# A change to a kernel

A Trainium2 kernel in raw Bass. Each change is traced through the code before it is run; then its result is given, and at the end why.

## The inputs

The reference program's inputs, by name, type and shape:

~~~text
x: float32 [6250, 128]
src: int32 [206250]
dst: int32 [206250]
edge_attr_48: float32 [206250, 48]
L0_gnn_w_self: float32 [128, 128]
L0_gnn_w_neigh: float32 [128, 128]
L0_gnn_b_neigh: float32 [128]
L1_gnn_Wl: float32 [128, 128]
L1_gnn_bl: float32 [128]
L1_gnn_Wr: float32 [128, 128]
L1_gnn_gn_weight: float32 [128]
L1_gnn_gn_bias: float32 [128]
L1_gnn_mean_scale: float32 [128]
L2_gnn_W: float32 [3, 128, 128]
L2_gnn_att_src: float32 [3, 4, 32]
L2_gnn_att_dst: float32 [3, 4, 32]
L2_gnn_bias: float32 [3, 128]
L3_gnn_u: float32 [64, 16]
L3_gnn_W1: float32 [288, 256]
L3_gnn_b1: float32 [256]
L3_gnn_W2: float32 [256, 128]
L3_gnn_b2: float32 [128]
~~~

## The kernel

This version passes the check below. Parts that the changes do not touch are left out, as marked.

~~~python
from collections import namedtuple
from contextlib import ExitStack
import concourse.bass as bass
from concourse import mybir
P = 128
D = 128
HEADS = 4
HC = D // HEADS
HW = HC + 1
AW = HEADS * HW
ROW = AW + HEADS
LAYERS = 3
# ... lines 13 to 15 left out
ROUND = 8
GROUP = 32
TG = 7
SD_W = 2 * P + 4
EPS = 1e-5
SLOPE = 0.2
PARTS = 3
LEAD = 8
BATCH = 4
# ... lines 25 to 31 left out
CELL_GROUP = 128 // SUB
# ... lines 33 to 39 left out
I32 = mybir.dt.int32
BF16 = mybir.dt.bfloat16
ALU = mybir.AluOpType
ACT = mybir.ActivationFunctionType
# ... lines 44 to 49 stand in the diff
    tiles = -(-nodes // (P * TG)) * TG
    chunks = -(-edges // P)
    slots = -(-(chunks + tiles - 1) // (2 * GROUP)) * 2 * GROUP
    blocks = slots // P if slots % P == 0 else slots // P + 1
# ... lines 54 to 56 left out
def build_graph_network(nc, g, a, out):
    NT, NS, NB, NR, NG = g.tiles, g.slots, g.blocks, g.rows, g.groups
    NTG = NT // TG
    KB = g.cell_blocks
    CG = KB * P // CELL_GROUP
    PER_BLOCK = P // CELL_GROUP
    CELLS = NT * SUB
    BW = CELLS * CELL_GROUP
    FREE = 1
    STEPS = GROUP // BATCH + 1
# ... lines 67 to 72 stand in the diff
    dst_rows = nc.dram_tensor("dst_rows", [NR + GROUP, P], BF16).ap()
    slot_masks = nc.dram_tensor("slot_masks", [3, NR + GROUP], F32).ap()
    segment_flags = nc.dram_tensor("segment_flags", [2, NR * P], BF16).ap()
    x_saved = nc.dram_tensor("x_saved", [NT * P, D], F32).ap()
    edge_stats = nc.dram_tensor("edge_stats", [NR * P, 2 * EA], F32).ap()
    with ExitStack() as ctx:
        def sb(name, shape, dt=F32):
            return ctx.enter_context(nc.sbuf_tensor(name, shape, dt))
        def sem(name):
            return ctx.enter_context(nc.semaphore(name))
        def sems(stage, names):
            return namedtuple(stage, names)(*[sem(f"{stage}_{n}") for n in names.split()])
        ctx.enter_context(nc.allow_non_contiguous_dma(reason="tables of indices, a few KB"))
# ... lines 86 to 92 stand in the diff
            taken[0] += size
            return arena[:, taken[0] - size:taken[0]]
        x_mem = sb("x_mem", [P, max(NT * D, P * KB + 2 * CELL_GROUP)])
        X = x_mem[:, 0:NT * D].rearrange("p (t d) -> p t d", d=D)
        H = carve(NT * ROW).rearrange("p (t w) -> p t w", w=ROW)
        acc = sb("acc", [P, NT * ROW])
        dst_local = sb("dst_local", [P, NR + 2 * GROUP])
        src_of = sb("src_of", [P, NR + 2 * GROUP])
        last_edge = sb("last_edge", [P, NR + 2 * GROUP], BF16)
# ... lines 102 to 108 stand in the diff
        node_stat = sb("node_stat", [P, 6, NT])
        degree, inv_degree, has_edge, no_edge_far, real_node, rows_before = (
            node_stat[:, k, :] for k in range(6))
        last_row = sb("last_row", [P, NT], I32)
# ... lines 113 to 119 left out
        acc_at = sb("acc_at", [1, CG + 4], I32)
# ... lines 121 to 127 left out
        w_att = sb("w_att", [D, LAYERS, D + 2 * HEADS])
        att_vec = sb("att_vec", [D, LAYERS, 2 * HEADS])
# ... lines 130 to 133 left out
        att_bias = sb("att_bias", [P, LAYERS, D])
# ... lines 135 to 137 left out
        WEIGHTS = 2 * LAYERS * HEADS + 18 + LAYERS
        GW = TG * D
        scratch_mem = carve(SCRATCH)
# ... lines 141 to 148 left out
        cat = over(6 * GW, P, TG, 3 * EA)
        ln_stats = sb("ln_stats", [P, TG, 6])
        ln_mean_var = sb("ln_mean_var", [P, TG, 2])
        ln_root = sb("ln_root", [P, 2, TG])
# ... lines 153 to 158 stand in the diff
        ea_sum = x_mem[0:2 * EA, 3 * SCAN:4 * SCAN]
        ea_flag = x_mem[0:2 * EA, 4 * SCAN:6 * SCAN].bitcast(BF16).rearrange("p (b m e) -> p b m e", b=2, m=2)
        ea_out = x_mem[:, 6 * SCAN:6 * SCAN + 4 * SCAN_CHUNKS * 2 * EA].rearrange(
            "p (b s c w) -> p b s c w", b=2, s=2, c=SCAN_CHUNKS)
        ea_now = bank[0:2 * EA, 0, 0:SCAN]
        half_of = sb("half_of", [2, 2 * EA], BF16)
        bound = sb("bound", [P, 2], I32)
# ... lines 166 to 183 left out
        big = gathered[:, :, :].rearrange("p a b -> p (a b)")
        at = 2 * NB * P
        sd_row = big[:, at:at + NB * SD_W].bitcast(I32).rearrange("p (k c) -> p k c", k=NB)
        dst_row = big[:, at + NB * SD_W:at + NB * (SD_W + P + 1)].rearrange("p (k c) -> p k c", k=NB)
        def part(n):
            return big[:, n * NB * P:(n + 1) * NB * P]
        src_now, edge_now, edge_before = (part(n).bitcast(I32).rearrange("p (k c) -> p k c", k=NB) for n in (2, 3, 4))
        edge_cmp = part(1).bitcast(I32).rearrange("p (k c) -> p k c", k=NB)
        sel = part(0)[:, 0:4 * P].rearrange("p (r q) -> p r q", r=4)
        pick_f = pick[:, :, :].rearrange("p a b -> p (a b)")
# ... lines 194 to 198 left out
        half = NB * (P + 1) + P
        dst_bf = scratch_mem[:, half:half + NB * P // 2].bitcast(BF16).rearrange("p (k c) -> p k c", k=NB)
        dst_tail = scratch_mem[0:GROUP, half + NB * P // 2:half + (NB + 1) * P // 2].bitcast(BF16)
        tile_cols = over(half + (NB + 1) * P // 2, P, NB, 33)
        w_turned = over(4 * GW, P, LAYERS, P)
        cell_now = [acc_f[:, n * NB * P:(n + 1) * NB * P].bitcast(I32).rearrange("p (k c) -> p k c", k=NB)
# ... lines 205 to 208 left out
        for home in (acc, dst_local, src_of):
            n = min(KB - first, (NT * ROW if home is acc else NR) // (2 * P))
# ... lines 211 to 221 left out
        Hp = carve(NT * PW // 2 + NT * PW % 2).bitcast(BF16)[:, 0:NT * PW].rearrange("p (t w) -> p t w", w=PW)
        cell_mem = [carve(BW // 2).bitcast(BF16) for _ in range(BUFS)]
        hot_src = carve(RING * P // 2).bitcast(BF16).rearrange("p (r e t) -> p r e t", e=P, t=PAIR)
        hot_cell = carve(RING * CELLS // 2).bitcast(BF16).rearrange("p (r e t) -> p r e t", e=CELLS, t=PAIR)
        place = carve(2 * P)
        folded = carve(D + 2)
        assert taken[0] <= ARENA
        masks_row = scratch_mem[0:1, 0:3 * (NR + GROUP)].rearrange("p (m n) -> p m n", m=3)
        line_a, line_b, line_c, line_d = (acc[0:1, n * NR:(n + 1) * NR] for n in range(4))
# ... lines 231 to 234 left out
        EARLY = GROUP * ROW // D
# ... lines 236 to 242 left out
        iota_nodes = sb("iota_nodes", [P, NT], I32)
# ... lines 244 to 248 left out
        win = over(4 * GW + LAYERS * P, P, 4, PER_BLOCK * KB).rearrange("p n (r k) -> p n r k", r=PER_BLOCK)
        chunk_idx = sb("chunk_idx", [P, SLOTS], I32)
        int_tmp = sb("int_tmp", [P, 2, NB], I32)
        win_i = over(4 * GW + LAYERS * P + 4 * PER_BLOCK * KB, P, PER_BLOCK * KB).bitcast(I32)
        sub_at = sb("sub_at", [P, 5])
        iota_i = over(GW, P, KEYS).bitcast(I32)
        quad = over(GW + 4 * P, P, P + 1)
        quad_i = over(GW + 6 * P - 16, P, P + 1).bitcast(I32)
        line_i = over(2 * GW + P, P, KEYS).bitcast(I32)
        iota_s = sb("iota_s", [P, 1 + KB], I32)
        acc_t = acc[:, :].rearrange("p (t w) -> p t w", w=ROW)
# ... lines 260 to 269 left out
        pre = sems("pre", "x_loaded weights_loaded tables_loaded zeroed iota merged kept prefixed spread cells_made "
                          "cells_stored dst_kept dst_stored indexed cells_gathered rows_gathered keyed turned_c copied_c "
# ... lines 272 to 274 left out
        d0 = sems("d0", "begun made cells kept moved0 moved1 moved2 moved3 summed folded joined added keyed")
        d1 = sems("d1", "summed folded joined added")
        tick = sem("pool_tick")
        pe_tick = sem("tensor_tick")
        dve_tick = sem("vector_tick")
        act_tick = sem("scalar_tick")
        table_stored = sem("table_stored")
# ... lines 282 to 284 left out
        n2 = sems("n2", "scaled turned copied product gelu joined gathered_sums colsum centred squares "
                        "summed colvar colroot norm_ready x_done")
        n3 = sems("n3", "scored weights weighed own_ready summed joined elu next turned copied hidden relu "
                        "product added stats_gathered stored")
        st = sems("stats", "x_kept loaded0 loaded1 placed scanned turned copied stored0 stored1 carried "
                           "carry_spread bound_loaded joined x_back")
# ... lines 291 to 296 stand in the diff
        UNITS = CELL_GROUP // UNIT
        BLOCKS_AT_ONCE = BUFS // PER_BLOCK
        assert CB * BUFS == CG and NT % (UNITS - 1) == 0
        SECOND = NT // (UNITS - 1)
# ... lines 301 to 303 left out
        RNG = GROUP // ROUND
        BACK_AT, SCALE_AT, ENDS_AT, CROSS_AT = 0, P, GROUP * PARTS * HEADS, GROUP * PARTS * HEADS + 2 * GROUP
        def region(k):
            return bank[:, 4 + k % (2 * BATCH) // 2, k % 2 * ROW:(k % 2 + 1) * ROW]
        SCANS = NR // (2 * SCAN_CHUNKS)
        SCANS_PER_GROUP = SCANS // (STATS_LAYERS * NG)
        assert SCANS_PER_GROUP * STATS_LAYERS * NG == SCANS and SCANS_PER_GROUP == 2
# ... lines 311 to 316 stand in the diff
                for step, by in steps:
                    if not isinstance(i, int) or 0 <= i + by < NTG:
                        step(i + by)
            ahead = max(by for _, by in steps)
# ... lines 321 to 328 left out
        def _(sp):
            sp.dma_start(edge_now, a["dst_line"][1:1 + NR * P].rearrange("(k q e) -> q k e", q=P, e=P)
# ... lines 331 to 335 left out
            sp.dma_start(edge_before, a["dst_line"][0:NR * P].rearrange("(k q e) -> q k e", q=P, e=P)
# ... lines 337 to 341 left out
            for n in range(LAYERS):
# ... lines 343 to 365 left out
            for n in range(LAYERS):
                sp.dma_start(att_bias[:, n, :], a["att_bias"][n, :].unsqueeze(0).to_broadcast([P, D])
                             ).then_inc(pre.weights_loaded, 16)
                weights += 1
            assert weights == WEIGHTS
# ... lines 371 to 376 stand in the diff
                             ).then_inc(pre.flags_stored, 16)
            sp.wait_ge(pre.changes, 1)
            sp.dma_start(change_rows.rearrange("(k q) e -> q k e", q=P), change
                         ).then_inc(pre.changes_stored, 16)
            sp.wait_ge(pre.dst_kept, 1)
            sp.dma_start(dst_rows[0:NR, :].rearrange("(k q) e -> q k e", q=P), dst_bf).then_inc(pre.dst_stored, 16)
            sp.dma_start(dst_rows[NR:NR + GROUP, :], dst_tail).then_inc(pre.dst_stored, 16)
# ... lines 384 to 391 left out
            def scan_loads(n, group, q):
                r = n * (NG * 2) + group * 2 + q
                sp.wait_ge(st.scanned, r - 1 + FREE)
                sp.dma_start(ea_in[:, q, :], a["edge_attr"][:, bass.ds(r * SCAN, SCAN)]).then_inc(st_loaded[q], 16)
                for half in range(2):
                    sp.dma_start(ea_flag[half * EA:(half + 1) * EA, q, :, :],
                                 segment_flags[:, bass.ds(half * EH + r * SCAN, SCAN)].unsqueeze(0)
# ... lines 399 to 410 left out
            with sp.Fori(0, CB - 1) as it:
                for f in range(BUFS):
                    sp.wait_ge(d1.summed, it * BUFS + f + 1)
                    sp.dma_start(cell_mem[f], cells_of(it * BUFS + f + BUFS)).then_inc(cells_moved[f], 16)
            with sp.Fori(0, NTG) as i:
                sp.wait_ge(tab.rows, 0 * NTG + i + 1 + FREE)
                sp.wait_ge(tab.parts, 0 * NTG + i + 1 + FREE)
# ... lines 418 to 424 stand in the diff
            def load_flags(slot, b):
                for view, col in ((start_flag, 0), (end_flag, 1)):
                    sp.dma_start(view[:, b, :].rearrange("s (h e) -> s h e", h=HEADS),
                                 change_rows[bass.ds(slot, GROUP), col:col + P].unsqueeze(1)
                                 .to_broadcast([GROUP, HEADS, P])).then_inc(att_flags[b], 16)
# ... lines 430 to 435 stand in the diff
            sp.wait_ge(pre.flags_stored, 32)
            for n in range(LAYERS):
                load_dst(0)
                for b in range(2):
                    load_flags(b * GROUP, b)
                if n < STATS_LAYERS:
                    for q in range(2):
# ... lines 443 to 455 stand in the diff
                if n < STATS_LAYERS:
                    for q in range(2):
                        scan_loads(n, NG - 1, q)
                if n < LAYERS - 1:
# ... lines 460 to 464 left out
            sp.wait_ge(att.summed, (LAYERS * NG + 1) * NBATCH)
            sp.dma_start(X_LAST[:, 0:EARLY, :], x_kept[:, 0:EARLY, :]).then_inc(st.x_back, 16)
            sp.wait_ge(att.summed, (LAYERS * NG + 2) * NBATCH)
# ... lines 468 to 474 left out
        def _(pool):
# ... lines 476 to 482 left out
            for k in range(KB):
                pool.indirect_dma_start(cell_row(k), None, edge_cells,
                                        bass.IndirectOffsetOnAxis(chunk_idx[:, k:k + 1], 0)
                                        ).then_inc(pre.cells_gathered, 16)
            pool.wait_ge(pre.edge_flags, 1)
            for k in range(NB):
                pool.indirect_dma_start(sd_row[:, k, :], None, a["chunks"],
                                        bass.IndirectOffsetOnAxis(chunk_idx[:, KB + k:KB + k + 1], 0)
                                        ).then_inc(pre.rows_gathered, 16)
            def own_rows(eng, n, i):
                eng.tensor_tensor(xc[:, :, :].rearrange("p t (h c) -> p t h c", h=HEADS),
                                  H[:, bass.ds(i * TG, TG), 0:AW].rearrange("p t (h c) -> p t h c",
# ... lines 495 to 506 left out
            def node_stats(i):
                for t in range(i * TG, (i + 1) * TG):
                    pool.indirect_dma_start(node_stats_in[:, t, :], None, edge_stats,
                                            bass.IndirectOffsetOnAxis(last_row[:, t:t + 1], 0)
# ... lines 511 to 536 left out
                pool.tensor_tensor(x_group, x_group, out_group, ALU.add).then_inc(n2.x_done, 1)
            for n in range(LAYERS):
                pool.wait_ge(table_stored, (n + 1) * 16 * NTG)
                if n == 0:
# ... lines 541 to 554 stand in the diff
                        pool.sem_inc(n3.summed, FREE)
                    pool.wait_ge(n3.weighed, n + 1)
                    if n == STATS_LAYERS - 1:
                        for i in range(NTG):
                            pool.wait_ge(n3.summed, n * NTG + i + FREE)
# ... lines 560 to 566 left out
                    else:
                        with pool.Fori(0, NTG) as i:
                            pool.wait_ge(n3.summed, n * NTG + i + FREE)
# ... lines 570 to 572 left out
        def _(act):
# ... lines 574 to 585 left out
            def scan_place(n, group, q):
                r = n * (NG * 2) + group * 2 + q
                act.wait_ge(st_loaded[q], 48 * (n * NG + 1) + group * 48)
# ... lines 589 to 596 left out
            def table_out(k, i):
                act.wait_ge(tab.product, k * NTG + i + 1)
                act.sem_inc(act_tick, 1)
                nc.scalar.copy(H[:, bass.ds(i * TG, TG), 0:AW].rearrange("p t (h c) -> p t h c",
# ... lines 601 to 620 left out
            nc.scalar.copy(dst_local[:, 0:NR], rows_a[:, 0:NR]).then_inc(pre.copied_a, 1)
            nc.scalar.copy(src_of[:, 0:NR], rows_b[:, 0:NR]).then_inc(pre.copied_a, 1)
# ... lines 623 to 635 left out
            def scan_copy(n, group, q, m):
                r = n * (NG * 2) + group * 2 + q
                act.wait_ge(st.turned, r * 2 + m + 1 + 2 * FREE)
                if m == 0:
                    act.wait_ge(st_stored[q], 32 * (n * NG + FREE) + group * 32)
# ... lines 641 to 643 left out
                if m == 1:
                    act.wait_ge(st.copied, r * 2 + 2 + 2 * FREE)
                    act.sem_inc(act_tick, 1)
                    for half in range(2):
                        act.dma_start(edge_stats.rearrange("(c e) w -> e c w", e=P)[
                            :, bass.ds(half * (NR // 2) + r * SCAN_CHUNKS, SCAN_CHUNKS), :],
                            ea_out[:, q, half, :, :]).then_inc(st_stored[q], 16)
# ... lines 651 to 664 left out
            act.sem_inc(n2.summed, FREE)
            with act.Fori(0, NTG) as i:
                act.wait_ge(n2.centred, i + 1)
                act.wait_ge(n2.summed, i + FREE)
# ... lines 669 to 679 left out
            def act_picks(where, slot):
                for k in range(ROUND):
                    nc.scalar.activation(pick_dist[:, k, :], col_index[:, :], ACT.Abs, scale=-1.0,
                                         bias=dst_local[:, bass.ds(slot + k, 1)])
                act.drain()
                nc.scalar.activation(pick[:, where:where + ROUND, :], pick_dist[:, :, :], ACT.Relu, scale=-1.0,
# ... lines 686 to 696 left out
            for n in range(LAYERS):
                for b in range(2):
                    nc.scalar.copy(staged_idx[:, b * GROUP:(b + 1) * GROUP],
                                   src_of[:, b * GROUP:(b + 1) * GROUP]).then_inc(att.staged, 1)
                if n == 0:
                    for stored in st_stored:
                        act.sem_inc(stored, 32 * FREE)
# ... lines 704 to 710 stand in the diff
                    act.wait_ge(att.shifted, head + 1)
                    nc.scalar.activation(prob, score[:, :, :], ACT.Exp).then_inc(att.prob, 1)
                    act.wait_ge(att.scale_rows, head + 1)
                    nc.scalar.activation(old_scale[:, :], bank[:, 3, SCALE_AT:SCALE_AT + HEADS], ACT.Exp
                                         ).then_inc(att.scale, 1)
                def act_group(it, b, head, ahead):
# ... lines 717 to 719 left out
                    for q in range(RNG):
# ... lines 721 to 726 left out
                        if head and q == 3:
                            act_exps(n * NG + g + 1, 1 - b)
                        if head:
                            act.wait_ge(att.summed, (n * NG + g + 2) * NBATCH + (q + 1) * (ROUND // BATCH))
                            act_picks(q * ROUND, it * (2 * GROUP) + (b + 1) * GROUP + q * ROUND)
                        if ahead and q < 2:
                            build_pick_t(n * NG + g + 3, q)
# ... lines 734 to 736 left out
                for part_no in range(2):
                    build_pick_t(n * NG + 1, part_no)
                for part_no in range(2):
                    build_pick_t(n * NG + 2, part_no)
                stage(0, 0, 0)
                act_exps(n * NG, 0)
                for it in range(PAIRS - 1):
                    for b in range(2):
                        act_group(it, b, True, True)
                act_group(PAIRS - 1, 0, True, False)
                act_group(PAIRS - 1, 1, False, False)
# ... lines 748 to 751 left out
                def exp_min(i):
                    act.wait_ge(n3.summed, n * NTG + i + 1 + FREE)
# ... lines 754 to 758 left out
                if n < LAYERS - 1:
# ... lines 760 to 782 left out
        def _(pe):
# ... lines 784 to 799 left out
            for n in range(LAYERS):
                pe.transpose(bank[:, n, 0:P], w_att[:, n, 0:D], ident[:, :]).then_inc(pre.w_made, 1)
            pe.wait_ge(pre.w_kept, 1)
            for n in range(LAYERS):
# ... lines 804 to 843 left out
            second_stage(BUFS - 1, 0, range(NT), 3 * D + 1).then_inc(d0.summed, 1)
# ... lines 845 to 847 left out
            with pe.Fori(0, CB) as it:
                for f in range(BUFS):
                    for u in range(UNITS):
# ... lines 851 to 863 left out
                        if u == UNITS - 1:
                            mm.then_inc(d0.summed, 1)
# ... lines 866 to 871 left out
            second_stage(BUFS - 1, 1, range(NT), 3 * D + 1).then_inc(d0.summed, 1)
# ... lines 873 to 890 left out
            def two_products(s, i, taken, w_own, w_mean, bias):
                pe.wait_ge(s.copied, 2 * i + 2)
                pe.wait_ge(taken, i + FREE)
                for t in range(TG):
                    pe.matmul(cols(4, t), tr_a[:, t, :], w_own, start=True, stop=False)
                    mm = pe.matmul(cols(4, t), tr_b[:, t, :], w_mean, start=False, stop=bias is None)
                    if bias is not None:
# ... lines 898 to 912 left out
            with pe.Fori(0, CB) as it:
                for f in range(BUFS):
# ... lines 915 to 920 left out
                    second_stage(f, f % 2, range(NT // 2, NT), 3 * D).then_inc(d1.summed, 1)
# ... lines 922 to 961 left out
            for n in range(LAYERS):
                def score_quarter(j, slot):
                    _, at = nc.values_load_multi_w_load_instructions(
                        offsets[32:33, bass.ds(slot + 4 * j, 4)], engines=[PE_E], min_val=0,
                        max_val=(NT - 1) * PARTS * HEADS, skip_runtime_bounds_check_because=BOUNDED)
                    for k in range(4 * j, 4 * j + 4):
                        mm = pe.matmul(bank[:, 2, k * PARTS * HEADS:(k + 1) * PARTS * HEADS], pick_t[:, k, :],
                                       dst_parts[:, bass.ds(at[k % 4], PARTS * HEADS)], start=True, stop=True)
                    if j == QG - 1:
                        mm.then_inc(att.dst_scored, 1)
                def scan_turn(n, group, q, m):
                    r = n * (NG * 2) + group * 2 + q
# ... lines 974 to 990 left out
                def turn_scores(head):
                    pe.wait_ge(att.scored, head + 1)
# ... lines 993 to 995 left out
                def turn_ends(head):
                    pe.wait_ge(att.firsts, head + 1)
# ... lines 998 to 1002 left out
                def turn_crossings(head):
                    pe.wait_ge(att.crossed, head + 1)
# ... lines 1005 to 1008 left out
                def turn_maxima(head):
                    pe.wait_ge(att.maxima, head + 1)
# ... lines 1011 to 1015 left out
                def spread_scale(head):
                    pe.wait_ge(att.picked, head * RNG + 1)
                    pe.wait_ge(att.used, head + 1)
                    pe.matmul(bank[:, 3, SCALE_AT:SCALE_AT + HEADS], pick[0:1, 0, :], log_scale[:, :],
                              start=True, stop=True).then_inc(att.scale_rows, 1)
                def score_some(first, last, slot, turned):
                    for j in range(first, last):
# ... lines 1023 to 1035 stand in the diff
                    g = it * 2 + b
# ... lines 1037 to 1043 stand in the diff
                            turn_ends(G + 1)
                        if head and m == 4:
                            turn_crossings(G + 1)
                        if head and m == 5:
                            turn_maxima(G + 1)
                        if n < STATS_LAYERS and m in (4, 5):
                            scan_turn(n, g, 0, m - 4)
                        if ahead and m == 5:
                            score_some(0, 2, slot, (G + 2) * 2)
                        if ahead and m == 6:
                            score_some(2, 5, slot, (G + 2) * 2)
                    if head:
                        spread_scale(G + 1)
                    if n < STATS_LAYERS:
                        scan_turn(n, g, 1, 0)
                    if ahead:
                        score_some(5, QG, slot, (G + 2) * 2)
                    if n < STATS_LAYERS:
                        scan_turn(n, g, 1, 1)
                score_some(0, QG, 0, n * NG * 2)
                turn_scores(n * NG)
                turn_ends(n * NG)
                turn_crossings(n * NG)
                turn_maxima(n * NG)
                score_some(0, QG, GROUP, (n * NG + 1) * 2)
                spread_scale(n * NG)
                for it in range(PAIRS - 1):
                    for b in range(2):
                        pe_group(it, b, True, True)
                pe_group(PAIRS - 1, 0, True, False)
                pe_group(PAIRS - 1, 1, False, False)
                if n < LAYERS - 1:
                    table_rows(n3.elu, n * NTG + FREE, n + 1, n + 1)
            pe.sem_inc(n3.added, FREE)
            with pe.Fori(0, NTG) as i:
# ... lines 1079 to 1093 left out
                half = TG * P // 2
                for m in range(2):
                    for c in range(2):
                        for part_no, (rows, tr) in enumerate(((P, tr_a), (2 * EA, tr_b), (EA, tr_c))):
                            mm = pe.matmul(bank[:, 6 * (1 - m) + c, 0:half],
                                           w1[0:rows, part_no, m * P:(m + 1) * P],
                                           tr[0:rows, :, :].rearrange("p t n -> p (t n)")[:, c * half:(c + 1) * half],
# ... lines 1101 to 1109 left out
        def _(dve):
# ... lines 1111 to 1213 left out
            dve.tensor_scalar(acc_at[:, 3:3 + CG].rearrange("p (k r) -> p r k", r=PER_BLOCK), win[0:1, 2, :, :], float(ROW), None,
# ... lines 1215 to 1256 left out
            dve.wait_ge(pre.w_made, LAYERS)
            dve.tensor_copy(w_turned[:, :, :], bank[:, 0:LAYERS, 0:P]).then_inc(pre.w_kept, 1)
            dve.wait_ge(pre.w_made, 2 * LAYERS + 2)
            dve.tensor_copy(w_att[:, :, D:D + 2 * HEADS], bank[:, 4:4 + LAYERS, 0:2 * HEADS])
# ... lines 1261 to 1263 left out
            dve.wait_ge(pre.rows_gathered, 16 * NB)
            dve.wait_ge(pre.cells_stored, 16)
            dve.tensor_copy(src_row, sd_row[:, :, 0:P])
            dve.tensor_copy(dst_row, sd_row[:, :, P:2 * P + 1])
# ... lines 1268 to 1285 left out
            dve.memset(dst_local[:, NR:], -1.0)
            dve.memset(src_of[:, NR:], 0.0)
            dve.memset(last_edge[:, NR:], 0.0)
            dve.memset(offsets[:, :], 0)
            then()
            dve.wait_ge(pre.turned, 4 * NB)
            dve.tensor_copy(last_edge[:, 0:NR], rows_a[:, 0:NR]).then_inc(pre.copied_b, 1)
            dve.tensor_scalar(offsets[0:1, 0:NR], rows_b[0:1, 0:NR], float(ROW), None, ALU.mult)
# ... lines 1294 to 1300 stand in the diff
            dve.memset(cell_mem[BUFS - 1], 0.0)
            dve.memset(place[:, :], 0.0)
            dve.memset(folded[:, :], 0.0).then_inc(d0.begun, 1)
            then()
            def put_sum(group, joined, added, width):
                _, at = nc.values_load_multi_w_load_instructions(
                    acc_at[0:1, bass.ds(group, 1)], engines=[DVE_E], min_val=0, max_val=(NT - 2) * ROW,
                    skip_runtime_bounds_check_because=BOUNDED)
                dve.wait_ge(joined[0], joined[1])
                dve.wait_ge(added[0], added[1])
                rows = acc[:, bass.ds(at[0], 2 * ROW)].rearrange("p (t w) -> p t w", t=2)[:, :, 0:width]
                dve.tensor_tensor(rows, rows, bank[:, 6, :].rearrange("p (t w) -> p t w", t=2)[:, :, 0:width], ALU.add
                                  ).then_inc(added[0], 1)
            def fold(group, b, summed, width):
                dve.tensor_scalar(place[:, :], col256[:, :], rel_node[:, bass.ds(group, 1)], None, ALU.is_equal)
                dve.wait_ge(summed[0], summed[1])
# ... lines 1317 to 1324 left out
            with dve.Fori(0, CB) as it:
                for f in range(BUFS):
                    group = it * BUFS + f
                    block, at = f // PER_BLOCK, f % PER_BLOCK * CELL_GROUP
                    dve.tensor_copy(now[:, f % 2, :, :],
                                    key_lo[:, bass.ds(it * (2 * P * BLOCKS_AT_ONCE), 2 * P * BLOCKS_AT_ONCE)].rearrange(
                                        "p (k x s) -> p k x s", k=BLOCKS_AT_ONCE, x=2)[:, block, :, at:at + CELL_GROUP])
                    then()
                    for u in range(UNITS):
# ... lines 1334 to 1345 left out
                        if u == 4:
                            fold(group, f % 2, (d0.summed, group + 1), D + 1).then_inc(d0.folded, 1)
            then()
            dve.sem_inc(d0.keyed, 1)
            for k in range(3):
                put_sum(CG + k, (d0.joined, CG + 1 + k), (d0.added, CG + 1 + k), D + 1)
                if k < 2:
                    fold(CG + k, k, (d0.summed, CG + 1 + k), D + 1).then_inc(d0.folded, 1)
# ... lines 1354 to 1356 left out
            def scan_edges(n, group, q):
                r = n * (NG * 2) + group * 2 + q
# ... lines 1359 to 1440 left out
            dve.tensor_copy(line_c, rows_a[0:1, 0:NR])
            dve.tensor_copy(line_d, rows_b[0:1, 0:NR])
            then()
            dve.tensor_tensor(line_a[:, 1:NR], line_c[:, 1:NR], line_d[:, 0:NR - 1], ALU.is_equal)
            dve.tensor_tensor(line_b[:, 0:NR], line_c, line_d, ALU.is_equal)
            then()
            dve.tensor_tensor(line_c, line_a[:, 0:NR], line_b[:, 0:NR], ALU.mult)
            dve.tensor_tensor(line_d[:, 0:NR - 1], line_a[:, 1:NR], line_b[:, 0:NR - 1], ALU.mult)
            then()
            dve.tensor_scalar(masks_row[:, 0, 0:NR], line_a[:, 0:NR], 1.0, -FAR, ALU.subtract, ALU.mult)
            dve.tensor_scalar(masks_row[:, 1, 0:NR], line_c, 1.0, -FAR, ALU.subtract, ALU.mult)
            dve.tensor_scalar(masks_row[:, 2, 0:NR - 1], line_d[:, 0:NR - 1], 1.0, -FAR, ALU.subtract, ALU.mult
# ... lines 1453 to 1460 left out
            with dve.Fori(0, CB) as it:
                for f in range(BUFS):
                    group = it * BUFS + f
                    put_sum(group + 2, (d1.joined, group + 1), (d1.added, group + 1), D)
                    fold(group + 2, f % 2, (d1.summed, group + 1), D).then_inc(d1.folded, 1)
# ... lines 1466 to 1505 left out
            if NTG > 2:
                with dve.Fori(0, NTG - 2) as i:
                    centre(i + 1).then_inc(n2.centred, 1)
                    sum_squares(i).then_inc(n2.summed, 1)
# ... lines 1510 to 1513 left out
            for i in range(max(NTG - 2, 0), NTG):
                then()
                sums = sum_squares(i)
                sums.then_inc(n2.summed if i < NTG - 1 else n2.gathered_sums, 1)
# ... lines 1518 to 1525 left out
            def table_parts(k, i):
# ... lines 1527 to 1531 left out
                dve.tensor_copy(H[:, bass.ds(i * TG, TG), AW:ROW], scores[:, :, 0:HEADS])
                dve.tensor_copy(H[:, bass.ds(i * TG, TG), 0:AW].rearrange(
# ... lines 1534 to 1557 left out
            edp = bank[:, 2, 0:GROUP * PARTS * HEADS].rearrange("p (s m h) -> p h s m", m=PARTS, h=HEADS)
            back = bank[:, 3, BACK_AT:BACK_AT + P].rearrange("p (h s) -> p h s", h=HEADS)
            grp = bank[0:GROUP, 3, :]
            for n in range(LAYERS):
                if n:
# ... lines 1563 to 1579 stand in the diff
                                             ).then_inc(att.scored, 1)
                def first_scans(head, b, use):
                    dve.wait_ge(att_flags[b], 48 * (n * PAIRS + 1) + use * 48)
                    dve.wait_ge(att.score_rows, head + 1)
# ... lines 1584 to 1586 left out
                def carries(head, b):
                    dve.wait_ge(att.ends, head + 1)
# ... lines 1589 to 1598 left out
                def last_scans(head, b):
                    dve.wait_ge(att.cross_rows, head + 1)
# ... lines 1601 to 1605 left out
                    then()
                    dve.tensor_tensor(grp[:, P - 1::P], grp[:, P - 1::P], cross_rows[:, HEADS:2 * HEADS], ALU.max)
                    then()
                    dve.tensor_tensor_scan(grp, start_flag[:, b, :], grp, FAR, ALU.add, ALU.max)
# ... lines 1610 to 1623 stand in the diff
                    _, at = nc.values_load_multi_w_load_instructions(
                        offsets[0:1, bass.ds(slot, 1)], engines=[DVE_E], min_val=0, max_val=(NT - 1) * ROW,
                        skip_runtime_bounds_check_because=BOUNDED)
                    then()
                    dve.wait_ge(att.scale, G + 1)
                    first = acc[:, bass.ds(at[0], AW)].rearrange("p (h c) -> p h c", h=HEADS)
                    dve.tensor_tensor(first, first, old_scale[:, :].unsqueeze(2).to_broadcast([P, HEADS, HW]),
# ... lines 1631 to 1638 stand in the diff
                def add_batch(G, slot, m):
                    _, at = nc.values_load_multi_w_load_instructions(
                        offsets[0:1, bass.ds(slot + m * BATCH, BATCH)], engines=[DVE_E], min_val=0,
                        max_val=(NT - 1) * ROW, skip_runtime_bounds_check_because=BOUNDED)
                    dve.wait_ge(att.summed, (G + 2) * NBATCH + m + 1)
                    dve.sem_inc(dve_tick, 1)
                    for k in range(BATCH):
                        row = acc[:, bass.ds(at[k], ROW)]
                        then()
                        done = dve.tensor_tensor(row, row, region(m * BATCH + k), ALU.add)
                    done.then_inc(att.added, 1)
                def dve_group(it, b, head, ahead):
                    g = it * 2 + b
                    G = n * NG + g
# ... lines 1653 to 1663 stand in the diff
                        if head and m == 1:
                            first_scans(G + 1, 1 - b, use)
                        if head and m == 2:
                            carries(G + 1, 1 - b)
# ... lines 1668 to 1674 stand in the diff
                    join_streams()
                score_edges(n * NG, 0, 0)
                first_scans(n * NG, 0, 0)
                carries(n * NG, 0)
                last_scans(n * NG, 0)
                shift_scores(n * NG, 0, 0)
                for it in range(PAIRS - 1):
                    for b in range(2):
                        dve_group(it, b, True, True)
                dve_group(PAIRS - 1, 0, True, False)
                dve_group(PAIRS - 1, 1, False, False)
                then()
                dve.wait_ge(att.dst_scored, (n + 1) * NG)
                if n == STATS_LAYERS - 1:
                    keep_carry()
                def heads(v):
                    return v[:, :, 0:AW].rearrange("p t (h c) -> p t h c", h=HEADS)
                dve.tensor_tensor(att_w[:, 0, :, :], H[:, :, AW:ROW], score_t, ALU.add)
                dve.tensor_tensor(att_w[:, 2, :, :], acc_t[:, :, AW:ROW],
# ... lines 1694 to 1714 left out
                def weigh_sums(i):
# ... lines 1716 to 1718 left out
                    if n == LAYERS - 1:
# ... lines 1720 to 1732 left out
                    done.then_inc(n3.summed, 1)
# ... lines 1734 to 1738 left out
                if n < LAYERS - 1:
# ... lines 1740 to 1783 left out
def kernel(x, src, dst, edge_attr_48, L0_gnn_w_self, L0_gnn_w_neigh, L0_gnn_b_neigh, L1_gnn_Wl, L1_gnn_bl,
# ... lines 1785 to 1812 left out
    for name in _ARGS:
        v = np.ascontiguousarray(arrays[name])
        feeds[f"in_{name}"] = v
        aps[name] = nc.dram_tensor(f"in_{name}", v.shape, mybir.dt.from_np(v.dtype), kind="ExternalInput").ap()
    out = nc.dram_tensor("out_x", (g.tiles * P, D), F32, kind="ExternalOutput").ap()
# ... lines 1818 to 1820 left out
~~~

## The check

Each version is built for the chip and then run in the instruction-level simulator with its race detector on. The run must end, and the outputs must be finite and agree with the reference within bounds. A version can fail by a data race, a semaphore race, a deadlock, NaN or inf, wrong values, a read of memory that it has not written, or a refusal by the build. The simulator fills memory that was never written with NaN and refuses most reads of bytes that still belong to an earlier tile.

## Change 1, to the kernel above

~~~diff
--- before.py
+++ after.py
@@ -44,6 +44,7 @@
 AX = mybir.AxisListType
 DVE_E = mybir.EngineType.DVE
 PE_E = mybir.EngineType.PE
+SP_E = mybir.EngineType.SP
 BOUNDED = "tile indices are clamped to the last tile when the table is made"
 Geometry = namedtuple("Geometry", "nodes edges tiles chunks slots blocks rows groups cell_blocks")
 def geometry(nodes, edges):
@@ -67,6 +68,7 @@
     NBATCH = GROUP // BATCH
     FREE_REGIONS = 1 + FREE
     table = nc.dram_tensor("row_table", [NT * P, ROW], F32).ap()
+    slot_src = nc.dram_tensor("slot_src", [NR, P], I32).ap()
     edge_cells = nc.dram_tensor("edge_cells", [NR, 2 * P], F32).ap()
     cell_rows = nc.dram_tensor("cell_rows", [CG, P, BW], BF16).ap()
     change_rows = nc.dram_tensor("change_rows", [NR, P + 1], F32).ap()
@@ -86,7 +88,7 @@
         bank = ctx.enter_context(nc.psum_tensor("bank", [P, 8, 512], F32))
         SCRATCH = 6 * TG * D + 3 * TG * EA
         DENSE = NT * PW // 2 + 1 + BUFS * BW // 2 + RING * (P + CELLS) // 2 + 2 * P + D + 2
-        ARENA = max(NT * ROW + 2 * GROUP * ROW + GROUP * P + SCRATCH, DENSE)
+        ARENA = max(NT * ROW + (2 * GROUP + 1) * ROW + GROUP * P + SCRATCH, DENSE)
         arena = sb("arena", [P, ARENA])
         taken = [0]
         def carve(size):
@@ -102,7 +104,7 @@
         offsets = sb("offsets", [64, NR + 2 * GROUP], I32)
         dst_score = sb("dst_score", [P, NT * HEADS])
         dst_parts = sb("dst_parts", [P, NT * PARTS * HEADS], BF16)
-        gathered = carve(2 * GROUP * ROW).rearrange("p (k w) -> p k w", w=ROW)
+        gathered = carve((2 * GROUP + 1) * ROW).rearrange("p (k w) -> p k w", w=ROW)
         pick = carve(GROUP * P).rearrange("p (k e) -> p k e", e=P)
         staged_idx = sb("staged_idx", [P, 2 * GROUP], I32)
         pick_dist = sb("pick_dist", [P, ROUND, P], BF16)
@@ -153,6 +155,7 @@
         ln_coef = sb("ln_coef", [P, 2, TG])
         rest = sb("rest", [P, TG, HEADS])
         minus_one = sb("minus_one", [P, 1])
+        row_at = sb("row_at", [1, 2, P], I32)
         minus_part = sb("minus_part", [P, 1])
         ea_in = x_mem[0:2 * EA, 0:2 * SCAN].rearrange("p (b e) -> p b e", b=2)
         ea_max = x_mem[0:2 * EA, 2 * SCAN:3 * SCAN]
@@ -291,6 +294,8 @@
         att = sems("att", "staged picked rows_loaded turned dst_scored summed added flags0 flags1 "
                           "scored score_rows firsts ends crossed cross_rows maxima max_back shifted prob "
                           "log_scale scale_rows scale weighted used")
+        att_ordered = [[sem(f"att{n}_ordered{b}") for b in range(2)] for n in range(LAYERS)]
+        rows_told = sem("rows_told")
         att_gathered = [[sem(f"att{n}_gathered{b}") for b in range(2)] for n in range(LAYERS)]
         cells_moved = [d0.moved0, d0.moved1, d0.moved2, d0.moved3]
         CB = CG // BUFS
@@ -311,6 +316,14 @@
         EH = NR * P // 2
         PAIRS = NG // 2
         QG = GROUP // 4
+        def first_slot(g):
+            return GROUP + 1 if g % 2 else g // 2 % 2
+        def ordered_slot(g):
+            return None if g % 2 or g == 0 else (0, GROUP - 1)[g // 2 % 2]
+        def landed(g):
+            return sum(GROUP - (ordered_slot(k) is not None) for k in range(g % 2, g + 1, 2))
+        def ordered(g):
+            return P * sum(ordered_slot(k) is not None for k in range(g % 4, g + 1, 4))
         block = ctx.enter_context(nc.Block())
         def over_groups(eng, steps):
             def run(i):
@@ -371,6 +384,9 @@
             def store_rows(i):
                 sp.dma_start(table.rearrange("(t p) w -> p t w", p=P)[:, bass.ds(i * TG, TG), :],
                              H[:, bass.ds(i * TG, TG), :]).then_inc(table_stored, 16)
+            sp.wait_ge(pre.rows_gathered, 16 * NB)
+            sp.dma_start(slot_src.rearrange("(k q) e -> q k e", q=P), sd_row[:, :, 0:P]
+                         ).then_inc(pre.dst_stored, 16)
             sp.wait_ge(pre.edge_flags, 1)
             for m, flags in enumerate((flag_a, flag_b)):
                 sp.dma_start(segment_flags[m, :].rearrange("(k q e) -> q k e", q=P, e=P), flags
@@ -418,7 +434,7 @@
                 store_rows(i)
             sp.wait_ge(pre.changes_stored, 16)
             sp.wait_ge(pre.masks_stored, 16)
-            sp.wait_ge(pre.dst_stored, 32)
+            sp.wait_ge(pre.dst_stored, 48)
             def load_dst(slot):
                 sp.dma_start(pick_t, dst_rows[bass.ds(slot, GROUP), :].unsqueeze(0).to_broadcast([P, GROUP, P])
                              ).then_inc(att.rows_loaded, 16)
@@ -430,6 +446,22 @@
                 sp.dma_start(masks[:, b, :, :],
                              slot_masks[:, bass.ds(slot, GROUP + 1)].unsqueeze(0)
                              .to_broadcast([HEADS, 3, GROUP + 1])).then_inc(att_flags[b], 16)
+            def tell_rows(g):
+                slot = g * GROUP + ordered_slot(g)
+                sp.dma_start(row_at[:, g // 2 % 2, :], slot_src[slot:slot + 1, :]).then_inc(rows_told, 16)
+            def order_rows(n, g, half):
+                G, b = n * NG + g, g // 2 % 2
+                if half == 0:
+                    sp.wait_ge(rows_told, 16 * (n * (PAIRS - 1) + g // 2))
+                    sp.wait_ge(att.summed, (G - 4 + 2 + 1) * NBATCH)
+                at = first_slot(g) + ordered_slot(g)
+                for e in range(half * P // 2, (half + 1) * P // 2, 16):
+                    _, row = nc.values_load_multi_w_load_instructions(
+                        row_at[0:1, b, e:e + 16], engines=[SP_E], min_val=0, max_val=NT * P - 1,
+                        skip_runtime_bounds_check_because=BOUNDED)
+                    for k in range(16):
+                        sp.dma_start(gathered[e + k:e + k + 1, at, :], table[bass.ds(row[k], 1), :]
+                                     ).then_inc(att_ordered[n][b], 16)
             sp.wait_ge(ln.normed, 3 * NTG + FREE)
             sp.dma_start(x_saved.rearrange("(t p) d -> p t d", p=P), X[:, :, :]).then_inc(st.x_kept, 16)
             sp.wait_ge(st.x_kept, 16)
@@ -443,13 +475,22 @@
                         scan_loads(n, 0, q)
                 sp.wait_ge(att.dst_scored, n * NG + 1)
                 load_dst(GROUP)
+                tell_rows(2)
+                sp.wait_ge(table_stored, (n + 1) * 16 * NTG)
+                order_rows(n, 2, 0)
                 for it in range(PAIRS - 1):
+                    if it + 2 < PAIRS:
+                        tell_rows(2 * (it + 2))
                     for b in range(2):
                         slot = it * (2 * GROUP) + b * GROUP
                         sp.wait_ge(att.dst_scored, n * NG + it * 2 + b + 2)
                         load_dst(slot + 2 * GROUP)
                         sp.wait_ge(att.used, n * NG + it * 2 + b + 1)
                         load_flags(slot + 2 * GROUP, b)
+                        if b == 0:
+                            order_rows(n, 2 * (it + 1), 1)
+                        elif it + 2 < PAIRS:
+                            order_rows(n, 2 * (it + 2), 0)
                         if n < STATS_LAYERS:
                             for q in range(2):
                                 scan_loads(n, it * 2 + b + 1, q)
@@ -541,14 +582,17 @@
                     pool.sem_inc(att.summed, 2 * NBATCH)
                 for it in range(PAIRS):
                     for b in range(2):
+                        g = it * 2 + b
                         pool.wait_ge(att.staged, n * (NG + 1) + it * 2 + b + 1)
                         for q in range(RNG):
                             pool.wait_ge(att.summed, (n * NG + it * 2 + b) * NBATCH + (q + 1) * (ROUND // BATCH))
                             pool.sem_inc(tick, 1)
-                            for k in range(q * ROUND, (q + 1) * ROUND):
-                                at = b * GROUP + k
+                            for at in range(b * (GROUP + 1) + q * ROUND, b * (GROUP + 1) + (q + 1) * ROUND):
+                                k = at - first_slot(g)
+                                if k < 0 or k >= GROUP or k == ordered_slot(g):
+                                    continue
                                 pool.indirect_dma_start(gathered[:, at, :], None, table,
-                                                        bass.IndirectOffsetOnAxis(staged_idx[:, at:at + 1], 0)
+                                                        bass.IndirectOffsetOnAxis(staged_idx[:, b * GROUP + k:b * GROUP + k + 1], 0)
                                                         ).then_inc(att_gathered[n][b], 16)
                 if n < LAYERS - 1:
                     if n == 0:
@@ -704,7 +748,7 @@
                 for q in range(RNG):
                     act_picks(q * ROUND, q * ROUND)
                 def stage(b, use, slot):
-                    act.wait_ge(att_gathered[n][b], 16 * GROUP + use * (16 * GROUP))
+                    act.wait_ge(att_gathered[n][b], 16 * landed(2 * use + b))
                     nc.scalar.copy(staged_idx[:, b * GROUP:(b + 1) * GROUP],
                                    src_of[:, bass.ds(slot + 2 * GROUP, GROUP)]).then_inc(att.staged, 1)
                 def act_exps(head, b):
@@ -1023,13 +1067,13 @@
                         if j % (QG // 2) == 0:
                             pe.wait_ge(att.turned, turned + j // (QG // 2) + 1)
                         score_quarter(j, slot)
-                def sum_batch(G, b, m):
+                def sum_batch(G, g, m):
                     if m % (ROUND // BATCH) == 0:
                         pe.wait_ge(att.picked, G * RNG + m // (ROUND // BATCH) + 1)
                     pe.wait_ge(att.weighted, G * NBATCH + m + 1)
                     pe.wait_ge(att.added, G * STEPS + m + FREE + (1 if m >= 2 else 0))
                     for k in range(m * BATCH, (m + 1) * BATCH):
-                        mm = pe.matmul(region(k)[:, 0:ROW], pick[:, k, :], gathered[:, b * GROUP + k, :],
+                        mm = pe.matmul(region(k)[:, 0:ROW], pick[:, k, :], gathered[:, first_slot(g) + k, :],
                                        start=True, stop=True)
                     mm.then_inc(att.summed, 1)
                 def pe_group(it, b, head, ahead):
@@ -1037,7 +1081,7 @@
                     G = n * NG + g
                     slot = it * (2 * GROUP) + (b + 2) * GROUP
                     for m in range(NBATCH):
-                        sum_batch(G, b, m)
+                        sum_batch(G, g, m)
                         if head and m == 2:
                             turn_scores(G + 1)
                         if head and m == 3:
@@ -1294,7 +1338,7 @@
             dve.tensor_scalar(offsets[32:33, 0:NR], rows_b[32:33, 0:NR], float(PARTS * HEADS), None, ALU.mult
                               ).then_inc(pre.copied_b, 1)
             dve.wait_ge(pre.changes_stored, 16)
-            dve.wait_ge(pre.dst_stored, 32)
+            dve.wait_ge(pre.dst_stored, 48)
             dve.wait_ge(pre.flags_stored, 32)
             then()
             dve.memset(acc[:, :], 0.0)
@@ -1563,17 +1607,19 @@
                     dve.memset(acc[:, :], 0.0)
                 dve.memset(carry_f[:, :], FAR)
                 dve.memset(carry_b[:, :], FAR)
-                def group_rows(b):
-                    return gathered[:, b * GROUP:(b + 1) * GROUP, :]
+                def group_rows(g):
+                    return gathered[:, first_slot(g):first_slot(g) + GROUP, :]
                 def score_edges(head, b, use):
                     dve.wait_ge(att.dst_scored, head + 1)
                     dve.sem_inc(dve_tick, 1)
                     dve.tensor_reduce(raw[:, :, :], edp, AX.X, ALU.add)
                     then()
-                    dve.wait_ge(att_gathered[n][b], 16 * GROUP + use * (16 * GROUP))
+                    dve.wait_ge(att_gathered[n][b], 16 * landed(2 * use + b))
+                    if ordered_slot(2 * use + b) is not None:
+                        dve.wait_ge(att_ordered[n][use % 2], 16 * ordered(2 * use + b))
                     dve.sem_inc(dve_tick, 1)
                     dve.tensor_tensor(raw[:, :, :], raw[:, :, :],
-                                      group_rows(b)[:, :, AW:ROW].rearrange("p s h -> p h s"), ALU.add)
+                                      group_rows(2 * use + b)[:, :, AW:ROW].rearrange("p s h -> p h s"), ALU.add)
                     then()
                     dve.scalar_tensor_tensor(out=score[:, :, :], in0=raw[:, :, :], scalar=SLOPE,
                                              in1=raw[:, :, :], op0=ALU.mult, op1=ALU.max
@@ -1610,14 +1656,14 @@
                     then()
                     dve.tensor_tensor_scan(seg_m[:, ::-1], end_flag[:, b, ::-1], grp[:, ::-1], FAR,
                                            ALU.add, ALU.max).then_inc(att.maxima, 1)
-                def shift_scores(head, b, slot):
+                def shift_scores(head, g, slot):
                     dve.wait_ge(att.max_back, head + 1)
                     dve.tensor_tensor(score[:, :, :], score[:, :, :], back, ALU.subtract
                                       ).then_inc(att.shifted, 1)
                     dve.tensor_tensor(log_scale[:, :], cross_rows[0:1, 0:HEADS],
                                       bank[0:1, 3, BACK_AT:BACK_AT + P:GROUP], ALU.subtract
                                       ).then_inc(att.log_scale, 1)
-                    dve.tensor_tensor(group_rows(b)[:, :, AW:ROW].rearrange("p s h -> p h s"), back,
+                    dve.tensor_tensor(group_rows(g)[:, :, AW:ROW].rearrange("p s h -> p h s"), back,
                                       last_edge[:, bass.ds(slot, GROUP)].unsqueeze(1)
                                       .to_broadcast([P, HEADS, GROUP]), ALU.mult).then_inc(att.used, 1)
                 def rescale(G, slot):
@@ -1631,8 +1677,8 @@
                                       ALU.mult).then_inc(att.added, 1)
                     dve.wait_ge(att.prob, G + 1)
                 tile_at = [None] * BATCH
-                def weigh(G, b, m):
-                    batch_rows = group_rows(b)[:, m * BATCH:(m + 1) * BATCH, 0:AW].rearrange("p s (h c) -> p s h c", h=HEADS)
+                def weigh(G, g, m):
+                    batch_rows = group_rows(g)[:, m * BATCH:(m + 1) * BATCH, 0:AW].rearrange("p s (h c) -> p s h c", h=HEADS)
                     dve.tensor_tensor(batch_rows, batch_rows,
                                       prob[:, :, m * BATCH:(m + 1) * BATCH].rearrange("p h s -> p s h").unsqueeze(3)
                                       .to_broadcast([P, BATCH, HEADS, HW]), ALU.mult).then_inc(att.weighted, 1)
@@ -1653,11 +1699,11 @@
                     slot = it * (2 * GROUP) + b * GROUP
                     use = it + b
                     rescale(G, slot)
-                    weigh(G, b, 0)
-                    weigh(G, b, 1)
+                    weigh(G, g, 0)
+                    weigh(G, g, 1)
                     for m in range(NBATCH):
                         if m + 2 < NBATCH:
-                            weigh(G, b, m + 2)
+                            weigh(G, g, m + 2)
                         add_batch(G, slot, m)
                         if head and m == 0:
                             score_edges(G + 1, 1 - b, use)
@@ -1668,7 +1714,7 @@
                         if head and m == 3:
                             last_scans(G + 1, 1 - b)
                         if head and m == 5:
-                            shift_scores(G + 1, 1 - b, slot + GROUP)
+                            shift_scores(G + 1, g + 1, slot + GROUP)
                         if n < STATS_LAYERS and m in (2, 6):
                             scan_edges(n, g, m // 4)
                 if n == STATS_LAYERS:
~~~

### Trace

1. The diff in order.
 - `SP_E`, and DRAM `slot_src` [NR,128] I32.
 - `gathered` grows from 64 to 65 rows of ROW=136 floats (544 bytes per partition), and its term in `ARENA` with it.
 - `row_at` [1,2,128] I32, 1024 bytes.
 - Seven semaphores: `att_ordered[n][b]` (six) and `rows_told`.
 - Helpers `first_slot`, `ordered_slot`, `landed`, `ordered`.
 - SP stores `sd_row[:, :, 0:P]` to `slot_src`; `pre.dst_stored` goes from 32 to 48 on SP and DVE.
 - SP `tell_rows`, `order_rows`, called in the layer loop.
 - Pool skips some slots and shifts others.
 - ACT `stage` and DVE `score_edges` use `landed`; DVE also waits on `att_ordered`.
 - PE `sum_batch` and DVE `group_rows`, `weigh`, `shift_scores` take g instead of b.

2. Slot map. `first_slot`: g=0 gives 0, g=2 gives 1, g=4 gives 0, odd g gives 33. So g=0 holds slots 0..31, g=2 holds 1..32, g=4 holds 0..31, and odd groups hold 33..64, all inside 65. `ordered_slot`: g=2 gives 31 (slot 32), g=4 gives 0 (slot 0), g=6 gives 31 (slot 32). The ordered slot of g is never among those of g-2, so its owner before is g-4.

3. Pool's share. For b=0 the range is 0..31. At g=2, at=0 gives k=-1 and is skipped; at=1..31 gives k=0..30, 31 gathers. At g=4, k=0 is skipped, 31 gathers. At g=0 all 32. For b=1, 33..64 gives k=0..31. Every row is fetched by Pool or by SP. `landed(0)`=32, `landed(2)`=63, `landed(4)`=94, and odd 32, 64: each agrees with the increments issued. The index column `b * GROUP + k` is the staged one.

4. Does Pool overwrite a row still being summed? It waits for `(G)*NBATCH + (q+1)*2`; with the preset of 16, that is batches up to 2q+1 of G-2, rows 0..8q+7. At g=4, slot 8q+7 held k=8q+6 of g=2, already summed. At g=2, slot 8q+7 held k=8q+7 of g=0, summed. At g=0 of a later layer the predecessor starts at 0 or 1, and the same bound holds. Closed.

5. SP's writes into the ordered slot. `sp.wait_ge(att.summed, (G - 4 + 2 + 1) * NBATCH)` is the full count for G-4. At n=0, g=2 it is 8, which only Pool's preset of 16 can satisfy, so SP also follows Pool's own start of that layer. At n=1, g=2 it names the previous layer's NG-2, the last possible holder of slot 32. At g=4 it names g=0, the last holder of slot 0. PE's sums follow `att.weighted`, so DVE's writes on those rows are finished too. Half 1 follows half 0 on SP.

6. Does DVE see all 128 rows? `ordered(2)`=128 on buffer 1, `ordered(4)`=128 on buffer 0, `ordered(6)`=256 on buffer 1. `use % 2` equals g//2%2 for even g. The wait is 16*128=2048, a full count of all 128 DMAs, which is the count the Trainium skill's DMA page asks for. Could g=6 increments meet the g=2 wait? They are issued only after g=2 is summed, which is after DVE's wait. PE reads behind `att.weighted`, so behind DVE.

7. `rows_told`. Per layer tells are g=2, then 4 to 2(PAIRS-1): PAIRS-1 of them. The wait for g=2 is n*(PAIRS-1)+1, for g=4 one more. At it=0 the tell of 4 comes after g=2's wait passed; the tell of 6 comes at it=1, after g=4's wait at it=0, b=1. Only one is in flight. The tell at it writes half it%2 of `row_at`, while half 1 of g=2(it+1) still reads the other. The earlier readers of that half loaded registers that SP's own earlier DMAs have already used.

8. Deadlock on SP? At it=0, b=0: `att.used` 1, then half 1 for g=2, no further wait. DVE needs g=2 ordered in `dve_group` of g=1, m=0. At it=0, b=1 SP waits for group 0 fully summed before `scan_loads(n, 2, q)`. Group 0 needs flags, dst rows and scans of group 0, loaded earlier; group 1's scans were loaded at b=0. Last trip it=PAIRS-2: half 1 for 2(PAIRS-1) is issued, and the `elif` is false. No cycle in the printed lines. `table_stored` at `(n + 1) * 16 * NTG` orders the table reads after the stores; the next layer's stores follow DVE's use of these rows.

9. The new preprocessing store. SP now waits for `pre.rows_gathered` ahead of `pre.edge_flags`. Pool issues those gathers after `pre.edge_flags`, which DVE raises. Could the gathers need SP's later stores? DVE waits for `cells_stored` before copying `dst_row`, from which `changes` appears to come, and SP waits for `changes` ahead of lines 384 to 391, so a cell store hidden there would already hang; Pool's leading waits are not printed. `slot_src` takes slot k*128+q from `sd_row[q,k]`, the same order as `dst_rows`. DVE's memsets over the arena wait for 48. SP reads `slot_src` after its own wait for 48. Lines that may touch `sd_row` between are left out.

10. Values. `row_at` holds raw I32 sources, the same data that `src_row` is copied from. Padding cannot be followed in print; a valid row suffices there if its weight is masked. Shapes are [1,136] to [1,136] and [1,128] to [1,128]; SP's DMAs touch SBUF and DRAM only, which is legal.

11. Is the count too large? `big` needs at least 645*NB floats inside 65*136=8840, so NB is at most 13, NR 1664, NG 52, PAIRS 26. A buffer then reaches at most 13*2048=26624, modest. Sixteen registers per load on SP, against four elsewhere, is the one unproven builder matter; the Trainium skill does not say.

12. `X_LAST[:, 0:EARLY, :]` with EARLY=32*136/128=34 covers 4352 floats. If that view starts at `gathered`, these are slots 0..31, released by `(LAYERS * NG + 1) * NBATCH`, the last even group. The last odd group sits at 33..64, so the early load stays clear of it.

13. Weighing. No printed line yields a fault. The riskiest new access is SP's write of slot 32 or 0 while g-2 is in use; the full `att.summed` wait on G-4 and the shifted map close it. Left-out aliases of `sd_row` and SP's register use remain as doubt. The forecast is a pass.

Verdict before the run: it passes the check (chance of passing: 77 in 100).

### Result

The version passed the check. It also gave the right result on a Trainium2 chip.

## Why change 1 passed

A near version failed with a semaphore race:

~~~text
SemaphoreRace: DVE (I-152809) waits for semaphore $112 pre_dst_stored >= 32, which can be met by SP (I-112) (incremented it to 32) and also by SP (I-113) (incremented it to 48): on hardware the wait may pass after either.
~~~

From that version to this one:

~~~diff
--- before.py
+++ after.py
@@ -1339,5 +1339,5 @@
                               ).then_inc(pre.copied_b, 1)
             dve.wait_ge(pre.changes_stored, 16)
-            dve.wait_ge(pre.dst_stored, 32)
+            dve.wait_ge(pre.dst_stored, 48)
             dve.wait_ge(pre.flags_stored, 32)
             then()
~~~

`pre.dst_stored` gains a third store. SP raises it by 16 for `slot_src`, 16 for `dst_rows[0:NR, :]` and 16 for `dst_tail`, so only 48 means all three have landed. The easiest place to break is DVE's `dve.wait_ge(pre.dst_stored, 48)`, which stands ahead of `dve.memset(acc[:, :], 0.0)`, `dve.memset(cell_mem[BUFS - 1], 0.0)`, `dve.memset(place[:, :], 0.0)` and `dve.memset(folded[:, :], 0.0)`. The stores read `sd_row`, `dst_bf` and `dst_tail`. Those views and the last three memset targets are carved from `arena`, likely over one another, since the line that restarts `taken` is left out.

The near version kept 32 there. Its message says SP's I-112, reaching 32, or I-113, reaching 48, can meet that wait. These two are likely the `dst_rows` and `dst_tail` stores, which are adjacent on SP.

The rule behind the message: a wait must not be one that can also be met, in place of an increment that it counted, by an increment that it did not count and that is ordered neither after the wait nor after the increments that it counted. The Trainium skill's DMA page gives the hardware reason: DMAs sharing a semaphore finish in no fixed order, and an intermediate value does not tell which bytes have landed. At 32 a store could still be reading its source. In the kernel before the change 32 was right, because only two stores raised the semaphore. At 48 no increment is left over; SP's own wait was raised too.

The trace in hindsight. The deciding words are in step 9: "DVE's memsets over the arena wait for 48". They close the real place, but the step neither adds the three stores of 16 nor says that 32 could be met by two increments. Step 13 ranks SP's write of slot 32 or 0 as riskiest instead.

Step 11 is false in "against four elsewhere": the printed loads elsewhere take four or one, as in `put_sum` and `rescale`, which load one.

The result settles the doubt about sixteen registers per load on SP, and the possible wait cycle around `pre.rows_gathered`, for this build and run. Steps 9 and 12 rest partly on left-out lines: Pool's leading waits, what may touch `sd_row`, and where `X_LAST` starts.

To carry over. When a change adds a DMA that increments an existing semaphore, recount the total and check every engine's wait on that semaphore, above all one that guards reuse of the DMA's source bytes.
